# A change to a kernel

A Trainium2 kernel in raw Bass. Each change is traced through the code before it is run; then its result is given, and at the end why.

## The kernel

This version passes the check below. Parts that the changes do not touch are left out, as marked.

~~~python
from contextlib import ExitStack
import concourse.bass as bass
from concourse import mybir
F32 = mybir.dt.float32
F32R = mybir.dt.float32r
BF16 = mybir.dt.bfloat16
I32 = mybir.dt.int32
U16 = mybir.dt.uint16
ALU = mybir.AluOpType
ACT = mybir.ActivationFunctionType
AX = mybir.AxisListType
P = 128
SUB = 4
SLOTS = 4
HOTS = 3
SUM_HOTS = 3
TURNS = 2
W = 22
QUAD = 32
EPS = 1e-5
COUNT_MAX = 4096
PREP_SPANS = 4
PREP_KEYS = 11
PREP_OFFS = 15
PREP_ALL = 17
def gnn_kernel(nc, x, src, dst, edge, Wm, bm, Wu, bu, gamma, beta, W1, b1, W2, b2, eps, out):
    N, D = x.shape
    E = edge.shape[0]
    HID = W1.shape[1]
    NT = -(-N // P)
    NP = NT * P
    TAIL = N - (NT - 1) * P
    FC = D // P
    KC = HID // P
    GE = SUB * P
    NG = -(-E // GE)
    ETAIL = E - (NG - 1) * GE
    GP = NG + 1
    HB = NT
    KW = HB * W
    AW = NP + W
    SWD = NP + QUAD
    QS = [(0, 512), (512, 512), (1024, 256)]
    NQ = len(QS)
    WU_ORDER = list(range(FC, 2 * FC)) + list(range(FC))
    assert ETAIL % 2 == 0 and ETAIL <= GE // 2 and D == GE and FC == 4 and sum(n for _, n in QS) == NP
    assert len(QS) == 3 and QS[2][1] * 2 == 512 and KW <= 256 and NT == 10
    EAGER = 2
    COUNTED = [min(NG, (4 * (n + 1) + 2) // 3) for n in range(NG)]
    COUNTS = [list(range(COUNTED[n - 1] if n else 0, COUNTED[n])) for n in range(NG)]
    FULL = COUNTED.index(NG)
    H0_AT = list(range(2, 2 + NT))
    T_AT = [4, 5, 6, 10, 11, 15, 16, 20, 21, 25]
    U_AT = [7, 12, 17, 22, 27, 32, 37, 42, 47, 52]
    HH_AT = [FULL - 3 + b for b in range(NT)]
    ASIDE = {n: ("product", EAGER + n) for n in range(FC + 1 - EAGER)}
    ASIDE |= {T_AT[b]: ("transpose", b) for b in range(NT)} | {U_AT[b]: ("u1", b) for b in range(NT)}
    ASIDE_ORDER = [("product", k) for k in range(EAGER)] + [ASIDE[n] for n in sorted(ASIDE)]
    ASIDE_BANK = {what: 6 + n % 2 for n, what in enumerate(ASIDE_ORDER)}
    GEN_AT = 29
    SMALL_AT = 16
    assert len(ASIDE) == FC + 1 - EAGER + 2 * NT and U_AT[-1] + 2 < FULL and GEN_AT not in ASIDE and GEN_AT - 1 not in ASIDE
    EARLY = FULL + 1
    FOLD_AT = FULL + 1
    CONV_AT = FULL + 1
    PIECE_AT = FULL + 2
    DEG_AT = PIECE_AT + 6
    HAS_AT = DEG_AT + 1
    OUT_AT = PIECE_AT + NT
    PIECES = [(q, c) for q in range(NQ) for c in range(NT)]
    IN_LOOP = NG - PIECE_AT
    assert IN_LOOP <= 2 * NT and HAS_AT + NT <= NG and DEG_AT < OUT_AT
    DEG_BANK = 2
    CHUNK_BANK = [0, 1, 4, 5]
    at = [-(-nc.sbuf_base // 64) * 64]
    def place(name, shape, dt, offset=None):
        size = mybir.dt.size(dt)
        for n in shape[1:]:
            size *= n
        if offset is None:
            offset = at[0]
            at[0] += -(-size // 32) * 32
        return nc.alloc_sbuf_tensor_at(name, shape, dt, offset=offset), offset
    X, x_at = place("X", [P, NT, D], F32)
    Hl, _ = place("Hl", [P, NT, D], F32R, x_at)
    Hh, _ = place("Hh", [P, NT, D], F32R)
    U, u_at = place("U", [P, NT, D], F32)
    A16, a16_at = place("A16", [P, HB, AW], U16)
    aggT, agg_at = place("aggT", [P, FC, SWD], F32)
    Wu1T, w1_at = place("Wu1T", [P, FC, D], F32)
    CT, _ = place("CT", [P, FC, D], F32)
    W1s, _ = place("W1s", [P, FC, HID], F32, w1_at)
# ... lines 93 to 99 left out
    TB = 3
    xt = [place(f"xt{i}", [P, D], F32, w1_at + i * 2048)[0] for i in range(TB)]
    PAIRS = -(-NG // 2)
# ... lines 103 to 111 left out
    AR, _ = place("AR", [P, NT, NP], F32R, stream_at)
    hid, _ = place("hid", [P, KC, NP], F32, stream_at)
    assert stream_at + NT * NP * 4 <= arc_at + NT * 256 * 4
    oneS = [place("oneS0", [P, 2, 2, P, 2], BF16)[0]]
    g_names = ["dst_f", "valid", "big", "hi_f", "srel", "lo_f", "key", "tmp"]
# ... lines 117 to 122 left out
    oneS += [place(f"oneS{s}", [P, 2, 2, P, 2], BF16, sources_at + (s - 1) * P * 16)[0] for s in range(1, HOTS)]
    assert sources_at + (HOTS - 1) * P * 16 <= arc_at + NT * 512 * 4
    genE, _ = place("genE", [P, SUB, D], F32, arc_at)
    idx_at = -(-at[0] // 32) * 32
# ... lines 127 to 136 left out
    idxT["hit"], _ = place("T_hit", [P, SUB, GP], F32, gen_at + SUB * P * 8)
    assert SUB * P * 8 + SUB * GP * 4 <= TB * 2048
    iotaF, _ = place("iotaF", [P, P], F32)
    iotaP, _ = place("iotaP", [P, 256, 2], BF16)
    ident, _ = place("ident", [P, P], F32)
    gammaB, _ = place("gammaB", [P, D], F32)
    buB, bu_at = place("buB", [P, D], F32)
    betaB, _ = place("betaB", [P, D], F32, bu_at)
    cbB, cb_at = place("cbB", [P, D], F32)
# ... lines 146 to 161 left out
    nunc, _ = place("nunc", [1, 2], I32)
    stats, _ = place("stats", [P, NT, 6], F32)
    mv, _ = place("mv", [P, NT, 2], F32)
    mv2, _ = place("mv2", [P, NT, 2], F32)
    ve, _ = place("ve", [P, NT], F32)
    ve2, _ = place("ve2", [P, NT], F32)
    rs, _ = place("rs", [P, NT], F32)
# ... lines 169 to 174 left out
    has, _ = place("has", [P, NT], F32)
    assert at[0] <= nc.sbuf_usable_end, at[0] - nc.sbuf_usable_end
    ctx = ExitStack()
    with ctx:
        ps = ctx.enter_context(nc.psum_tensor("ps", [P, 8, 512], F32))
        def sem(name):
            return ctx.enter_context(nc.semaphore(name))
        add_step = sem("add_step")
        agg_done = sem("agg_done")
        banks_zero = sem("banks_zero")
        bm_in = sem("bm_in")
        bmB_done = sem("bmB_done")
        bu_in = sem("bu_in")
        c_mm = sem("c_mm")
        cb_done = sem("cb_done")
        centered = sem("centered")
        consts = sem("consts")
        conv = sem("conv")
        counts_done = sem("counts_done")
        deg_mm = sem("deg_mm")
        counts_zero = sem("counts_zero")
        ct_done = sem("ct_done")
        ct_mm = sem("ct_mm")
        deg_step = sem("deg_step")
        eps_ready = sem("eps_ready")
# ... lines 200 to 233 left out
        late_in = sem("late_in")
        ln0 = sem("ln0")
        low0_ready = sem("low0_ready")
        most_ready = sem("most_ready")
# ... lines 238 to 265 left out
        u1_done = sem("u1_done")
        u1_mm = sem("u1_mm")
        ve1_ready = sem("ve1_ready")
        ve2_ready = sem("ve2_ready")
        ve_ready = sem("ve_ready")
# ... lines 271 to 289 left out
        TP = ETAIL // 2
        GEN = NG * (1 + HB)
        @block.sync
        def _(sp):
# ... lines 294 to 299 left out
            for n in range(NG):
# ... lines 301 to 311 left out
                if n == SLOTS - 1:
                    sp.dma_start(buB[:], bu.rearrange("(a d) -> a d", a=1).broadcast_to([P, D])).then_inc(bu_in, 16)
                if n == SMALL_AT:
                    sp.dma_start(b1C[:], b1.rearrange("(k p) -> p k", p=P), allow_slow_non_contiguous=True).then_inc(small_in, 16)
                if n == SMALL_AT + 4:
                    sp.dma_start(epsC[:], eps.rearrange("(a d) -> a d", a=1).broadcast_to([P, 1])).then_inc(small_in, 16)
                if n == SMALL_AT + 8:
                    sp.dma_start(gammaB[:], gamma.rearrange("(a d) -> a d", a=1).broadcast_to([P, D])).then_inc(late_in, 16)
                if n == GEN_AT + 2:
                    sp.wait_ge(prep, PREP_ALL)
                    uncovered = sp.value_load(nunc[0:1, 0:1], min_val=0, max_val=2 * E)
                    with sp.If(uncovered > 0):
                        sp.wait_ge(gen_turned, 2)
                        with sp.Fori(0, NT) as b:
                            with sp.Fori(0, NG - 1) as g:
                                sp.wait_ge(gen_mm, b * GEN + g + 1)
                                sp.dma_start(genE[:].rearrange("p (h j) d -> p h j d", h=2),
                                             edge_g[bass.ds(g, 1)].rearrange("g p h j d -> (g p) h j d")).then_inc(gen_ea_in, 16)
                            sp.wait_ge(gen_mm, b * GEN + NG)
                            sp.dma_start(genE[0:TP, 0:2, :], edge_tail).then_inc(gen_ea_in, 16)
                        sp.nop()
            sp.wait_ge(u1_done, NT)
            sp.dma_start(betaB[:], beta.rearrange("(a d) -> a d", a=1).broadcast_to([P, D])).then_inc(late_in, 16)
            sp.wait_ge(deg_step, 3 + NT)
            sp.dma_start(b2B[:], b2.rearrange("(a d) -> a d", a=1).broadcast_to([P, D])).then_inc(late_in, 16)
            sp.wait_ge(most_ready, 2)
            def load_x(b):
                if b >= TB:
                    sp.wait_ge(x1_ready, b - TB + 1)
                rows = P if b < NT - 1 else TAIL
                sp.dma_start(xt[b % TB][0:rows, :], x[b * P:b * P + rows, :]).then_inc(xt_in[b % TB], 16)
            for b in range(NT):
                load_x(b)
            sp.wait_ge(x1_ready, NT)
# ... lines 346 to 356 left out
        def _(pool):
# ... lines 358 to 368 left out
            pool.wait_ge(consts, 3)
            pool.wait_ge(ve_ready, 1)
            nc.gpsimd.tensor_tensor(rs0[:], ve[:], mhalf[:], ALU.pow).then_inc(rs_ready, 1)
            def low_h0(b):
                pool.wait_ge(hi0_ready, b + 1)
                pool.wait_ge(hT_mm, b + 1)
                nc.gpsimd.tensor_tensor(Hl[:, b, :], X[:, b, :], Hh[:, b, :].bitcast(F32), ALU.subtract).then_inc(low0_ready, 1)
            def add_sums_of(n):
                _, loaded = nc.values_load_multi_w_load_instructions(
                    offrow[0:1, n * 4:n * 4 + 2].bitcast(I32), engines=(mybir.EngineType.Pool,), min_val=0, max_val=(NP << 16) - 1,
                    skip_runtime_bounds_check_because="a pair of least indices of nodes")
                for half, first in enumerate((loaded[0] & 0xFFFF, loaded[0] >> 16)):
                    first = nc.s_assert_within(first, 0, NP - 1, skip_runtime_bounds_check_because="each is the least of indices of nodes")
                    cols = aggT[:, :, bass.ds(first, W)]
                    if half == 0:
                        pool.wait_ge(turned_out, n + 1)
                    if n > 0 or half > 0:
                        pool.wait_ge(early_step, n * 2 + half)
                    sums = turned_sums[n % TURNS][:].rearrange("p (f q) -> p f q", f=FC)[:, :, half * QUAD:half * QUAD + W]
                    nc.gpsimd.tensor_tensor(cols, sums, cols, ALU.add).then_inc(early_step, 1)
# ... lines 389 to 399 left out
            for k in range(NT + 1):
                if k < NT:
                    pool.wait_ge(ve1_ready, k + 1)
                    nc.gpsimd.tensor_tensor(rs[:, k:k + 1], ve[:, k:k + 1], mhalf[:, 0:1], ALU.pow).then_inc(rs1_ready, 1)
                if k > 0:
                    b = k - 1
# ... lines 406 to 417 left out
        def _(act):
# ... lines 419 to 421 left out
            def wuT(n):
                k = WU_ORDER[n]
                act.wait_ge(wuT_mm, n + 1)
                nc.scalar.copy(Wu1T[:, k, :] if k < FC else Wu2T[:, k - FC, :], ps[:, 6 + n % 2, :]).then_inc(wuT_done, 1)
            def product_out(k):
                act.wait_ge(ct_mm, k + 1)
                nc.scalar.copy(CT[:, k, :], ps[:, ASIDE_BANK["product", k], :]).then_inc(ct_done, 1)
            def zero_counts(first, last):
                words = A16[:, first:last, :].bitcast(F32)
                nc.scalar.activation(words, iotaF[:, 0:1].rearrange("p (a b) -> p a b", a=1).broadcast_to(list(words.shape)), ACT.Copy,
                                     scale=0.0).then_inc(counts_zero, 1)
            act.wait_ge(consts, 1)
# ... lines 434 to 437 left out
            def packed_copy(n):
                act.wait_ge(sums_done, n + 1)
                if n >= TURNS:
                    act.wait_ge(turned, n - TURNS + 1)
                nc.scalar.copy(packed_sums[n % TURNS][:], ps[:, n % 2, 0:D // 2]).then_inc(packed_out, 1)
            def turned_copy(n):
                act.wait_ge(turned, n + 1)
                if n >= TURNS:
                    act.wait_ge(early_step, (n - TURNS + 1) * 2)
                nc.scalar.copy(turned_sums[n % TURNS][:], ps[:, 2 + n % 2, 0:D // 2]).then_inc(turned_out, 1)
            def h0(b):
                if b == 0:
                    act.wait_ge(nb_ready, 1)
                nc.scalar.activation(X[:, b, :], X[:, b, :], ACT.Relu, bias=nb0[:, b:b + 1], scale=rs0[:, b:b + 1]).then_inc(h0_ready, 1)
            def transposed_h0(b):
                act.wait_ge(hT_mm, b + 1)
                nc.scalar.copy(U[:, b, :], ps[:, ASIDE_BANK["transpose", b], :]).then_inc(hT_done, 1)
            def high_h0(b):
                act.wait_ge(h0_ready, b + 1)
                nc.scalar.copy(Hh[:, b, :], X[:, b, :]).then_inc(hi0_ready, 1)
            def piece_conv(i):
                q, c = PIECES[i]
                if i == 0:
                    act.wait_ge(add_step, 2 * NG)
                if q == 1:
                    act.wait_ge(piece_mm, c + 1)
                if q == 2:
                    act.wait_ge(piece_mm, 2 * NT)
                start, cols = QS[q]
                nc.scalar.copy((ARd if q == 2 else ARc)[:, c, :], A16[:, c, start:start + cols]).then_inc(piece_ready, 1)
            product_out(0)
            act.wait_ge(prep, PREP_OFFS)
            act.dma_start(offrow[:].rearrange("a (g k) -> a g k", k=4), offs[0:NG, :]).then_inc(offs_in, 16)
            nc.scalar.activation(aggT[:], iotaF[:, 0:1].rearrange("p (a b) -> p a b", a=1).broadcast_to([P, FC, SWD]), ACT.Copy, scale=0.0).then_inc(sums_zero, 1)
            for k in range(1, EAGER):
                product_out(k)
            for n in range(NG):
                if n < EARLY:
                    packed_copy(n)
                if 0 < n <= EARLY:
                    turned_copy(n - 1)
                if n - 1 in ASIDE:
                    kind, k = ASIDE[n - 1]
                    if kind == "product" and k < FC:
                        product_out(k)
                    elif kind == "transpose":
                        transposed_h0(k)
                for b in range(NT):
                    if H0_AT[b] == n:
                        h0(b)
                    if HH_AT[b] == n:
                        high_h0(b)
                if CONV_AT <= n < CONV_AT + 2 * NT:
# ... lines 491 to 494 left out
            nc.scalar.activation(warm[:], onesF[:], ACT.Gelu).then_inc(eps_ready, 1)
            for i in range(NG - CONV_AT, len(PIECES)):
                piece_conv(i)
            act.wait_ge(most_ready, 2)
# ... lines 499 to 501 left out
            with act.If(large > COUNT_MAX):
                for c in range(NT):
                    ins = nc.scalar.copy(AR[:, c, :], A16[:, c, 0:NP])
                ins.then_inc(extra_conv, 1)
                act.wait_ge(extra_add, NQ)
            def full_conv(c):
                nc.scalar.copy(AR[:, c, :], A16[:, c, 0:NP]).then_inc(conv, 1)
            def h0_again(b):
                act.wait_ge(xt_in[b % TB], 16 * (b // TB + 1))
                if b >= TB:
                    act.wait_ge(o_sum, b - TB + 1)
                nc.scalar.activation(h0t[b % TB][:], xt[b % TB][:], ACT.Relu, bias=nb0[:, b:b + 1], scale=rs0[:, b:b + 1]).then_inc(h0t_ready, 1)
            def gelu(b):
                act.wait_ge(t_ready, b + 1)
                nc.scalar.activation(tt[b % TB][:], tt[b % TB][:], ACT.Gelu).then_inc(g_ready, 1)
            def h1(b):
                act.wait_ge(nb2_ready, b + 1)
                act.wait_ge(piece_mm, 2 * NT + b + 1)
                nc.scalar.activation(X[:, b, :], U[:, b, :], ACT.Relu, bias=nb[:, b:b + 1], scale=rs2[:, b:b + 1]).then_inc(h1_ready, 1)
            def h1_high(b):
                act.wait_ge(h1_ready, b + 1)
                nc.scalar.copy(Hh[:, b, :], X[:, b, :]).then_inc(hi1_ready, 1)
            def h1T(b):
                act.wait_ge(h1T_mm, b + 1)
                act.wait_ge(c_mm, b + 1)
                nc.scalar.activation(aggT[:, :, b * P:(b + 1) * P], ps[:, 6 + b % 2, :].rearrange("p (f n) -> p f n", f=FC),
                                     ACT.Copy, scale=eps1[:, 0:1]).then_inc(h1T_done, 1)
# ... lines 529 to 541 left out
            def hidden(start, cols, n):
                for k in range(KC):
                    act.wait_ge(hid_mm, n * KC + k + 1)
                    nc.scalar.activation(hid[:, k, bass.ds(start, cols)], ps[:, CHUNK_BANK[k % 4], 0:cols], ACT.Relu,
                                         bias=b1C[:, k:k + 1]).then_inc(hid_done, 1)
# ... lines 547 to 550 left out
        def _(dve):
            V = nc.vector
            count = [0]
            def step(ins):
                count[0] += 1
                ins.then_inc(prep, 1)
                dve.wait_ge(prep, count[0])
            V.memset(ps[:, 0:2, 0:256], 0.0).then_inc(banks_zero, 1)
            dve.wait_ge(consts, 2)
            V.tensor_scalar(ident[:], iotaF[:], pid[:, 0:1], None, ALU.is_equal).then_inc(ident_ready, 1)
            dve.wait_ge(idx_in, 64)
            G = slice(0, NG)
            def halves(t):
                return t[G, :].rearrange("g (h p) -> g h p", h=2)
# ... lines 565 to 583 left out
            def index_table(q, name):
                dve.wait_ge(idxT_mm, q + 1)
                turned_table = ps[:, 2 + q, 0:SUB * GP].rearrange("p (j g) -> p j g", j=SUB)[:, :, 0:NG]
                if name == "srel":
                    V.tensor_copy(idxT[name][:, :, 0:NG], turned_table).then_inc(idxT_done, 1)
                else:
                    V.tensor_copy(pairT[name][:, 0:NG].rearrange("p g h j -> p (h j) g"), turned_table).then_inc(idxT_done, 1)
                dve.wait_ge(idxT_done, q + 1)
            def sums_hots(n):
                if n >= SUM_HOTS:
                    dve.wait_ge(sums_done, n - SUM_HOTS + 1)
                n1 = idxT["srel"][:, :, n:n + 1].broadcast_to([P, SUB, W])
                V.tensor_tensor(oneD[n % SUM_HOTS][:], iotaF[:, 0:W].rearrange("p (a n) -> p a n", a=1).broadcast_to([P, SUB, W]), n1,
                                ALU.is_equal).then_inc(hotD_ready, 1)
            def pair_hots(p, hot, width, name, ready):
                if p >= HOTS:
                    dve.wait_ge(counts_done, 2 * (p - HOTS + 1))
                groups = min(2, NG - 2 * p)
                halves_of = 2 * groups
                iota = iotaP[:, 0:width].rearrange("p (a c) j -> p a c j", a=1).broadcast_to([P, halves_of, width, 2])
                mine = pairT[name][:, 2 * p:2 * p + groups].rearrange("p g h (a j) -> p (g h) a j", a=1).broadcast_to([P, halves_of, width, 2])
                V.tensor_tensor(hot[p % HOTS][:, 0:groups].rearrange("p g h c j -> p (g h) c j"), iota, mine, ALU.is_equal).then_inc(ready, 1)
            def key_hots(p):
                pair_hots(p, oneK, KW, "key", hotK_ready)
            def source_hots(p):
                pair_hots(p, oneS, P, "lo", hotS_ready)
            def offsets(n):
                _, loaded = nc.values_load_multi_w_load_instructions(
                    offrow[0:1, n * 4:n * 4 + 2].bitcast(I32), engines=(mybir.EngineType.DVE,), min_val=0, max_val=(NP << 16) - 1,
                    skip_runtime_bounds_check_because="a pair of least indices of nodes")
                return [nc.s_assert_within(first, 0, NP - 1, skip_runtime_bounds_check_because="each is the least of indices of nodes")
                        for first in (loaded[0] & 0xFFFF, loaded[0] >> 16)]
            def add_counts(m, half, first):
                cols = A16[:, :, bass.ds(first, W)]
                if half == 0:
                    dve.wait_ge(counts_done, m + 1)
                if m > 0 or half > 0:
                    dve.wait_ge(add_step, m * 2 + half)
                V.tensor_tensor(cols, ps[:, 4 + m % 2, half * KW:(half + 1) * KW].rearrange("p (h w) -> p h w", w=W), cols, ALU.add).then_inc(add_step, 1)
            def turn_blocks(n):
                dve.wait_ge(sums_done, n + 1)
                if n < TURNS + EARLY:
                    dve.wait_ge(early_step, (n - TURNS + 1) * 2)
                else:
                    dve.wait_ge(sum_step, (n - TURNS + 1 - EARLY) * 2)
                V.transpose(turned_sums[n % TURNS][:], ps[:, n % 2, 0:D // 2]).then_inc(blocks_turned, 1)
            def add_sums_of(n, half, first):
                cols = aggT[:, :, bass.ds(first, W)]
                if half == 0:
                    dve.wait_ge(blocks_turned, n + 1 - EARLY)
                if n == EARLY and half == 0:
                    dve.wait_ge(early_step, 2 * EARLY)
                else:
                    dve.wait_ge(sum_step, (n - EARLY) * 2 + half)
                sums = turned_sums[n % TURNS][:].rearrange("p (h k w) -> p h k w", h=2, w=QUAD)[:, half, :, 0:W]
                V.tensor_tensor(cols, sums, cols, ALU.add).then_inc(sum_step, 1)
            def bias_out():
                dve.wait_ge(ct_mm, FC + 1)
                V.tensor_copy(cbB[:], ps[:, ASIDE_BANK["product", FC], :]).then_inc(cb_done, 1)
            def u1(b):
                if b == 0:
                    dve.wait_ge(bu_in, 16)
                dve.wait_ge(u1_mm, b + 1)
                V.tensor_tensor(U[:, b, :], ps[:, ASIDE_BANK["u1", b], :], buB[:], ALU.add).then_inc(u1_done, 1)
            def fold(c):
                if c > 1:
                    dve.wait_ge(fold_step, c - 1)
                here = A16[:, c, 0:NP]
                if c == 1:
                    dve.wait_ge(add_step, 2 * NG)
                    dve.wait_ge(u1_mm, NT)
                before = A16[:, 0, 0:NP] if c == 1 else acc[:]
                V.tensor_tensor(Dsum[:] if c == HB - 1 else acc[:], before, here, ALU.add).then_inc(fold_step, 1)
            def degrees():
                dve.wait_ge(deg_mm, 1)
                V.tensor_reduce(most1_f[0:1, 0:1], ps[0:1, DEG_BANK, 256:256 + P], AX.X, ALU.max).then_inc(most_ready, 1)
                dve.wait_ge(most_ready, 1)
                V.tensor_copy(most1[0:1, 0:1], most1_f[0:1, 0:1]).then_inc(most_ready, 1)
                V.tensor_scalar(degs[:], ps[:, DEG_BANK, 384:384 + NT], 1.0, None, ALU.max).then_inc(deg_step, 1)
                V.tensor_scalar(has[:], ps[:, DEG_BANK, 384:384 + NT], 1.0, None, ALU.min).then_inc(deg_step, 1)
                dve.wait_ge(deg_step, 2)
                V.reciprocal(rdeg[:], degs[:]).then_inc(deg_step, 1)
            def has_bias(b):
                if b == 0:
                    dve.wait_ge(deg_step, 3)
                    dve.wait_ge(u1_done, NT)
                    dve.wait_ge(cb_done, 1)
                V.scalar_tensor_tensor(U[:, b, :], cbB[:], has[:, b:b + 1], U[:, b, :], ALU.mult, ALU.add).then_inc(deg_step, 1)
            def piece_out(q, f):
                start, cols = QS[q]
                part = aggT[:, f, start:start + cols]
                V.tensor_tensor(part, ps[:, 4 + f, 0:cols], part, ALU.add).then_inc(agg_done, 1)
            index_table(0, "srel")
            for n in range(SUM_HOTS):
                sums_hots(n)
            dve.wait_ge(consts, 6)
            index_table(1, "key")
            key_hots(0)
            index_table(2, "lo")
            source_hots(0)
            for p in range(1, HOTS - 1):
                key_hots(p)
                source_hots(p)
            dve.wait_ge(x_in, 32)
            for b in range(NT):
                V.bn_stats(stats[:, b, :], X[:, b, :]).then_inc(ln0, 1)
            dve.wait_ge(ln0, NT)
            for b in range(NT):
                V.bn_aggr(mv[:, b, :], stats[:, b, :]).then_inc(ln0, 1)
            dve.wait_ge(ln0, 2 * NT)
            V.tensor_scalar(ve[:], mv[:, :, 1], EPS, None, ALU.add).then_inc(ve_ready, 1)
            dve.wait_ge(offs_in, 16)
            step(V.tensor_reduce(nunc_f[0:1, 0:1], offrow[:].rearrange("a (g k) -> a k g", k=4)[:, 2, :], AX.X, ALU.add))
            step(V.tensor_copy(nunc[0:1, 0:1], nunc_f[0:1, 0:1]))
            assert count[0] == PREP_ALL
            dve.wait_ge(counts_zero, 2)
            count_first, sum_first = offsets(0), None
            for n in range(NG):
                if n > EARLY:
                    turn_blocks(n - 1)
                    sum_first = offsets(n - 1)
                if n > 0 and n - 1 + SUM_HOTS < NG:
                    sums_hots(n - 1 + SUM_HOTS)
                for m in COUNTS[n]:
                    first = count_first
                    add_counts(m, 0, first[0])
                    ahead = m // 2 + HOTS - 1
                    if m % 2 == 0 and ahead < PAIRS:
                        key_hots(ahead)
                    elif ahead < PAIRS:
                        source_hots(ahead)
                    if m + 1 < NG:
                        count_first = offsets(m + 1)
                    add_counts(m, 1, first[1])
                if n == OUT_AT:
                    dve.wait_ge(piece_mm, NT)
                    dve.wait_ge(sum_step, (n - 1 - EARLY) * 2)
                    for f in range(FC):
                        piece_out(0, f)
                    dve.wait_ge(agg_done, FC)
                if n > EARLY:
                    for half in range(2):
                        add_sums_of(n - 1, half, sum_first[half])
                if n == 2:
                    dve.wait_ge(rs_ready, 1)
                    V.scalar_tensor_tensor(nb0[:], mv[:, :, 0], -1.0, rs0[:], ALU.mult, ALU.mult).then_inc(nb_ready, 1)
                if n - 1 in ASIDE:
                    kind, k = ASIDE[n - 1]
                    if kind == "product" and k == FC:
                        bias_out()
                if n - 2 in U_AT:
                    u1(U_AT.index(n - 2))
                for c in range(1, HB):
                    if FOLD_AT + (c - 1) // 2 == n:
                        fold(c)
                if n == FOLD_AT + HB // 2:
                    dve.wait_ge(fold_step, HB - 1)
                    V.tensor_reduce(most[:], Dsum[:], AX.X, ALU.max).then_inc(fold_step, 1)
                if n == DEG_AT:
                    degrees()
                if HAS_AT <= n < HAS_AT + NT:
                    has_bias(n - HAS_AT)
                if n == GEN_AT:
                    dve.wait_ge(add_step, COUNTED[n] * 2)
                    uncovered = dve.value_load(nunc[0:1, 0:1], min_val=0, max_val=2 * E)
                    with dve.If(uncovered > 0):
                        dve.wait_ge(early_step, n * 2)
                        V.tensor_scalar(valid[G, :], dst_f[G, :], 1.0, None, ALU.add).then_inc(gen_prep, 1)
                        V.memset(idxT["hit"][:], 0.0).then_inc(gen_out, 1)
                        dve.wait_ge(gen_prep, 1)
                        V.tensor_tensor(big[G, :], valid[G, :], big[G, :], ALU.mult).then_inc(gen_prep, 1)
                        dve.wait_ge(gen_prep, 2)
                        V.tensor_scalar(big[G, :], big[G, :], 1.0, None, ALU.subtract).then_inc(gen_prep, 1)
                        for q, name in enumerate(("hi", "dE")):
                            dve.wait_ge(gen_turned, q + 1)
# ... lines 759 to 763 left out
                        with dve.Fori(0, NT) as b:
                            with dve.Fori(0, NG) as g:
                                dve.wait_ge(gen_mm, b * GEN + g + 1)
                                for j in range(SUB):
                                    last = V.tensor_scalar(genD[:, j, :], iotaF[:], idxT["dE"][:, j, bass.ds(g, 1)], None, ALU.is_equal)
                                last.then_inc(gen_hot, 1)
                                dve.wait_ge(gen_mm, b * GEN + g + 2)
# ... lines 771 to 773 left out
                            with dve.Fori(0, HB) as h:
                                V.tensor_scalar(idxT["hit"][:, :, 0:NG], idxT["hi"][:, :, 0:NG], 0.0, None, ALU.is_equal).then_inc(gen_step, 1)
                                with dve.Fori(0, NG) as g:
                                    dve.wait_ge(gen_step, b * (2 * HB + 2) + h * 2 + 1)
                                    dve.wait_ge(gen_mm, b * GEN + NG + h * NG + g + 1)
                                    for j in range(SUB):
                                        V.tensor_scalar(genS[:, j, :], iotaP[:, 0:P, 0], idxT["lo"][:, j, bass.ds(g, 1)], None, ALU.is_equal)
                                        last = V.tensor_scalar(genK[:, j, :], iotaP[:, 0:P, 0], idxT["dE"][:, j, bass.ds(g, 1)],
                                                               idxT["hit"][:, j, bass.ds(g, 1)], ALU.is_equal, ALU.mult)
# ... lines 783 to 786 left out
                                    dve.wait_ge(gen_add, b * GEN + NG + h * NG + g + 1)
                                V.tensor_scalar(idxT["hi"][:, :, 0:NG], idxT["hi"][:, :, 0:NG], -1.0, None, ALU.add).then_inc(gen_step, 1)
                                dve.wait_ge(gen_step, b * (2 * HB + 2) + h * 2 + 2)
                            V.tensor_scalar(idxT["hi"][:, :, 0:NG], idxT["hi"][:, :, 0:NG], float(HB), None, ALU.add).then_inc(gen_step, 1)
                            V.tensor_scalar(idxT["dE"][:, :, 0:NG], idxT["dE"][:, :, 0:NG], float(-P), None, ALU.add).then_inc(gen_step, 1)
                            dve.wait_ge(gen_step, (b + 1) * (2 * HB + 2))
                        V.nop()
# ... lines 794 to 818 left out
            with dve.If(large > COUNT_MAX):
                dve.wait_ge(extra_conv, 1)
                extra(0)
            def packed(first):
                return ps[:, first:first + 2, :].rearrange("p k (g n) -> p (k g) n", g=2)
            def add_sums(products, start):
                part = aggT[:, :, start:start + products.shape[-1]]
                return V.tensor_tensor(part, products, part, ALU.add)
            def update(b):
                dve.wait_ge(c_mm, b + 1)
                V.scalar_tensor_tensor(tt[b % TB][:], ps[:, 2 + b % 2, :], rdeg[:, b:b + 1], U[:, b, :], ALU.mult, ALU.add).then_inc(t_ready, 1)
            def add_h0(b):
                dve.wait_ge(g_ready, b + 1)
                dve.wait_ge(h0t_ready, b + 1)
                V.tensor_tensor(tt[b % TB][:], tt[b % TB][:], h0t[b % TB][:], ALU.add).then_inc(o_sum, 1)
            def o_moments(b):
                dve.wait_ge(o_sum, b + 1)
                V.bn_stats(stats[:, b, :], tt[b % TB][:]).then_inc(o_stats, 1)
            def o_moments2(b):
                dve.wait_ge(o_stats, b + 1)
                V.bn_aggr(mv[:, b, :], stats[:, b, :]).then_inc(o_aggr, 1)
            def o_variance(b):
                dve.wait_ge(o_aggr, b + 1)
                V.tensor_scalar(ve[:, b:b + 1], mv[:, b, 1:2], EPS, None, ALU.add).then_inc(ve1_ready, 1)
            def center(b):
                dve.wait_ge(o_aggr, b + 1)
                V.scalar_tensor_tensor(tt[b % TB][:], tt[b % TB][:], mv[:, b, 0:1], gammaB[:], ALU.subtract, ALU.mult).then_inc(centered, 1)
            def add_beta(b):
                dve.wait_ge(h0t_ready, b + 1)
                V.tensor_tensor(xt[b % TB][:], xt[b % TB][:], betaB[:], ALU.add).then_inc(xb_ready, 1)
            def add_x(b):
                dve.wait_ge(centered, b + 1)
                dve.wait_ge(rs1_ready, b + 1)
                dve.wait_ge(xb_ready, b + 1)
                V.scalar_tensor_tensor(U[:, b, :], tt[b % TB][:], rs[:, b:b + 1], xt[b % TB][:], ALU.mult, ALU.add).then_inc(x1_ready, 1)
            def x1_moments(b):
                dve.wait_ge(x1_ready, b + 1)
                V.bn_stats(stats[:, b, :], U[:, b, :]).then_inc(x1_stats, 1)
            def x1_moments2(b):
                dve.wait_ge(x1_stats, b + 1)
                V.bn_aggr(mv2[:, b, :], stats[:, b, :]).then_inc(x1_aggr, 1)
            def x1_variance(b):
                dve.wait_ge(x1_aggr, b + 1)
                V.tensor_scalar(ve2[:, b:b + 1], mv2[:, b, 1:2], EPS, None, ALU.add).then_inc(ve2_ready, 1)
            def shift(b):
                dve.wait_ge(rs2_ready, b + 1)
                V.scalar_tensor_tensor(nb[:, b:b + 1], mv2[:, b, 0:1], -1.0, rs2[:, b:b + 1], ALU.mult, ALU.mult).then_inc(nb2_ready, 1)
            def low_h1(b):
                dve.wait_ge(hi1_ready, b + 1)
                dve.wait_ge(h1T_mm, b + 1)
                V.tensor_tensor(Hl[:, b, :], X[:, b, :], Hh[:, b, :].bitcast(F32), ALU.subtract).then_inc(split1, 1)
            dve.wait_ge(late_in, 48)
            dve.wait_ge(deg_step, 3 + NT)
            STEPS = [(update, 0), (center, 2), (add_h0, 1), (add_x, 2), (o_moments, 1), (shift, 3), (x1_moments, 2), (add_beta, 1), (o_moments2, 1),
# ... lines 873 to 900 left out
        def _(pe):
            T = nc.tensor
            pe.wait_ge(ident_ready, 1)
            def transpose_wu(n):
                k = WU_ORDER[n]
                for o in range(FC):
                    last = T.transpose(ps[:, 6 + n % 2, o * P:(o + 1) * P], WuN[:, o, k * P:(k + 1) * P], ident[:])
                last.then_inc(wuT_mm, 1)
            for n in range(2 * FC):
                if n == 0 or n == FC // 2:
                    pe.wait_ge(wu2_in[n // (FC // 2)], 16)
                if n == FC:
# ... lines 913 to 916 left out
            def product(k):
                if k < 2:
                    pe.wait_ge(wuT_done, 2 * FC - 1 + k)
                if k == FC:
                    pe.wait_ge(bmB_done, 1)
                for m in range(FC):
                    last = T.matmul(ps[:, ASIDE_BANK["product", k], :], WmN[:, m, k * P:(k + 1) * P] if k < FC else bmB[:, m, :], Wu2T[:, m, :],
                                    start=m == 0, stop=m == FC - 1)
                last.then_inc(ct_mm, 1)
            def transpose_indices(mine, to, ready):
                for j in range(SUB):
                    cols = slice((j // 2) * (GE // 2) + j % 2, (j // 2 + 1) * (GE // 2), 2)
                    last = T.transpose(ps[:, to, j * GP:j * GP + NG], mine[0:NG, cols], ident[0:NG, 0:NG])
                last.then_inc(ready, 1)
            pe.wait_ge(wm_in, 16)
            product(0)
            pe.wait_ge(prep, PREP_KEYS)
            for q, mine in enumerate((srel, key, lo_f)):
                transpose_indices(mine, 2 + q, idxT_mm)
            for k in range(1, EAGER):
                product(k)
            pe.wait_ge(idxT_done, 3)
            pe.wait_ge(banks_zero, 1)
            def sums(n):
                s, h = n % SLOTS, n % SUM_HOTS
                pe.wait_ge(hotD_ready, n + 1)
                pe.wait_ge(ea_in[s], 16 * (n // SLOTS + 1))
                if 2 <= n < EARLY + 2:
                    pe.wait_ge(packed_out, n - 1)
                elif n >= 2:
                    pe.wait_ge(blocks_turned, n - 1 - EARLY)
                if n < EARLY:
                    for j in range(2):
# ... lines 950 to 965 left out
            def counts(m):
                sources, keys = [t[m // 2 % HOTS][:, m % 2] for t in (oneS, oneK)]
                pe.wait_ge(hotK_ready, m // 2 + 1)
                pe.wait_ge(hotS_ready, m // 2 + 1)
                if m >= 2:
                    pe.wait_ge(add_step, (m - 1) * 2)
                for j in range(SUB):
                    last = T.matmul(ps[:, 4 + m % 2, (j // 2) * KW:(j // 2 + 1) * KW], sources[:, j // 2, :, j % 2], keys[:, j // 2, :, j % 2],
                                    start=j % 2 == 0, stop=j % 2 == 1)
                last.then_inc(counts_done, 1)
            def turn(n):
                pe.wait_ge(packed_out, n + 1)
                if n >= 2:
                    pe.wait_ge(turned_out, n - 1)
                for c in range(2):
                    last = T.transpose(ps[:, 2 + n % 2, c * P:(c + 1) * P], packed_sums[n % TURNS][:, c * P:(c + 1) * P], ident[:])
                last.then_inc(turned, 1)
            def degree_products():
                pe.wait_ge(fold_step, HB)
                T.transpose(ps[0:1, DEG_BANK, 256:256 + P], most[:], ident[:])
                for d in range(NT):
                    last = T.matmul(ps[:, DEG_BANK, 384 + d:385 + d], Dsum[:, d * P:(d + 1) * P], onesF[:, 0:1], start=True, stop=True)
                last.then_inc(deg_mm, 1)
            def transpose_h0(b):
                pe.wait_ge(h0_ready, b + 1)
                for f in range(FC):
                    last = T.transpose(ps[:, ASIDE_BANK["transpose", b], f * P:(f + 1) * P], X[:, b, f * P:(f + 1) * P], ident[:])
                last.then_inc(hT_mm, 1)
            def u1(b, first):
                pe.wait_ge(hT_done, b + 1)
                for f in range(first, first + 2):
                    last = T.matmul(ps[:, ASIDE_BANK["u1", b], :], U[:, b, f * P:(f + 1) * P], Wu1T[:, f, :], start=f == 0, stop=f == FC - 1)
                if first == 2:
                    last.then_inc(u1_mm, 1)
            def bank_free(what):
                kind, k = what
                if kind == "product" and k < FC:
                    pe.wait_ge(ct_done, k + 1)
                elif kind == "product":
                    pe.wait_ge(cb_done, 1)
                elif kind == "transpose":
                    pe.wait_ge(hT_done, k + 1)
                else:
                    pe.wait_ge(u1_done, k + 1)
            def aside(kind, k):
                order = ASIDE_ORDER.index((kind, k))
                if order >= 2:
                    bank_free(ASIDE_ORDER[order - 2])
                if kind == "product":
                    product(k)
                elif kind == "transpose":
                    transpose_h0(k)
                else:
                    u1(k, 0)
            def bank(chunk, f, cols):
                if chunk == "A":
                    return ps[:, CHUNK_BANK[f], 0:cols]
                first = {"B": 2, "C": 6, "E": 2, "D": 0}[chunk]
                return ps[:, first + f // 2, (f % 2) * 256:(f % 2) * 256 + cols]
            NODES = {"A": QS[0], "D": QS[2], "E": QS[2], "B": (QS[1][0], 256), "C": (QS[1][0] + 256, 256)}
            def piece(i):
                q, c = PIECES[i]
                if c == 0 and q == 0:
                    for what in ASIDE_ORDER[-2:]:
                        bank_free(what)
                if q == 0:
                    pe.wait_ge(low0_ready, c + 1)
                if c == 0 and q == 2:
                    pe.wait_ge(sum_step, 2 * (NG - EARLY))
                pe.wait_ge(piece_ready, i + 1)
                start, cols = QS[q]
                for f in range(FC):
                    rows = slice(f * P, (f + 1) * P)
                    if c == 0 and q == 0 and f < 2:
                        pe.wait_ge(add_step, 2 * NG)
                    if c == 0 and q == 1:
                        pe.wait_ge(agg_done, f + 1)
                    to = bank("D", f, cols) if q == 2 else ps[:, 4 + f, 0:cols]
                    here = (ARd if q == 2 else ARc)[:, c, :]
                    T.matmul(to, Hh[:, c, rows], here, start=c == 0 and (q < 2 or f % 2 == 0), stop=False)
                    last = T.matmul(to, Hl[:, c, rows], here, start=False, stop=c == NT - 1 and (q < 2 or f % 2 == 1))
                last.then_inc(piece_mm, 1)
            for n in range(NG):
                sums(n)
                if 0 < n <= EARLY:
                    turn(n - 1)
                if n == DEG_AT - 1:
                    degree_products()
                for m in COUNTS[n]:
                    counts(m)
                if n - 1 in U_AT:
                    u1(U_AT.index(n - 1), 2)
                if n in ASIDE:
                    aside(*ASIDE[n])
                if n == GEN_AT:
                    pe.wait_ge(prep, PREP_ALL)
                    uncovered = pe.value_load(nunc[0:1, 0:1], min_val=0, max_val=2 * E)
                    with pe.If(uncovered > 0):
                        for what in ASIDE_ORDER[:ASIDE_ORDER.index(ASIDE[max(k for k in ASIDE if k < GEN_AT)]) + 1][-2:]:
                            bank_free(what)
                        pe.wait_ge(gen_prep, 3)
                        for q, mine in enumerate((hi_f, big)):
                            transpose_indices(mine, 6 + q, gen_turned)
                        pe.wait_ge(gen_out, 3)
# ... lines 1070 to 1107 left out
            def times_A(b, chunk):
                pe.wait_ge(split1, b + 1)
                pe.wait_ge(conv, b + 1)
                start, cols = NODES[chunk]
                for f in range(FC):
                    to, rows = bank(chunk, f, cols), slice(f * P, (f + 1) * P)
                    T.matmul(to, Hh[:, b, rows], AR[:, b, start:start + cols], start=b == 0 and (cols == 512 or f % 2 == 0), stop=False)
                    last = T.matmul(to, Hl[:, b, rows], AR[:, b, start:start + cols], start=False, stop=b == NT - 1 and (cols == 512 or f % 2 == 1))
                return last
            def transpose_h1(b):
                pe.wait_ge(h1_ready, b + 1)
                if b >= 2:
                    pe.wait_ge(h1T_done, b - 1)
                for f in range(FC):
                    last = T.transpose(ps[:, 6 + b % 2, f * P:(f + 1) * P], X[:, b, f * P:(f + 1) * P], ident[:])
                last.then_inc(h1T_mm, 1)
# ... lines 1124 to 1138 left out
            def late(count):
                for _ in range(count):
                    piece(late_pieces.pop(0))
# ... lines 1142 to 1179 left out
            def hidden(start, cols, n):
                for k in range(KC):
                    pe.wait_ge(hid_done, n * KC + k + 1)
                    for f in range(FC):
                        last = T.matmul(ps[:, CHUNK_BANK[k % 4], 0:cols], W1s[:, f, k * P:(k + 1) * P], aggT[:, f, bass.ds(start, cols)],
                                        start=f == 0, stop=f == FC - 1)
                    last.then_inc(hid_mm, 1)
# ... lines 1187 to 1199 left out
_INS = ['x', 'src', 'dst', 'edge_attr_512', 'L0_gnn_Wm', 'L0_gnn_bm', 'L0_gnn_Wu', 'L0_gnn_bu', 'L0_gnn_gamma',
        'L0_gnn_beta', 'L1_gnn_W1', 'L1_gnn_b1', 'L1_gnn_W2', 'L1_gnn_b2', 'L1_gnn_eps']
_OUTS = [((1250, 512), 'float32')]
def kernel(**inputs):
# ... lines 1204 to 1209 left out
    for name in _INS:
        a = _np.ascontiguousarray(inputs[name])
        arrays[f"in_{name}_dram"] = a
        args.append(nc.dram_tensor(f"in_{name}_dram", a.shape, _mybir.dt.from_np(a.dtype), kind="ExternalInput").ap())
    for i, (shape, dtype) in enumerate(_OUTS):
        dt = _mybir.dt.from_np(_np.dtype(dtype))
        args.append(nc.dram_tensor(f"out_{i}_dram", shape, dt, kind="ExternalOutput").ap())
# ... lines 1217 to 1220 left out
~~~

## The check

Each version is built for the chip and then run in the instruction-level simulator with its race detector on. The run must end, and the outputs must be finite and agree with the reference within bounds. A version can fail by a data race, a semaphore race, a deadlock, NaN or inf, wrong values, a read of memory that it has not written, or a refusal by the build. The simulator fills memory that was never written with NaN and refuses most reads of bytes that still belong to an earlier tile.

## Change 1, to the kernel above

~~~diff
--- before.py
+++ after.py
@@ -45,27 +45,31 @@
     WU_ORDER = list(range(FC, 2 * FC)) + list(range(FC))
     assert ETAIL % 2 == 0 and ETAIL <= GE // 2 and D == GE and FC == 4 and sum(n for _, n in QS) == NP
     assert len(QS) == 3 and QS[2][1] * 2 == 512 and KW <= 256 and NT == 10
-    EAGER = 2
+    EAGER = FC - 1
+    MOMENTS = [4, 7, NT]
     COUNTED = [min(NG, (4 * (n + 1) + 2) // 3) for n in range(NG)]
     COUNTS = [list(range(COUNTED[n - 1] if n else 0, COUNTED[n])) for n in range(NG)]
     FULL = COUNTED.index(NG)
     H0_AT = list(range(2, 2 + NT))
-    T_AT = [4, 5, 6, 10, 11, 15, 16, 20, 21, 25]
-    U_AT = [7, 12, 17, 22, 27, 32, 37, 42, 47, 52]
-    HH_AT = [FULL - 3 + b for b in range(NT)]
+    T_AT = [4, 5, 6] + list(range(9, 9 + 6 * (NT - 3), 6))
+    QUARTERS = [n for n in range(7, FULL) if len(COUNTS[n]) == 1 or (n % 6 == 0 and 6 < n < 48)]
+    U_AT = [QUARTERS[b * FC:(b + 1) * FC] for b in range(NT)]
+    HH_AT = [FULL - 2, FULL] + [FULL + 2 + b for b in range(NT - 2)]
     ASIDE = {n: ("product", EAGER + n) for n in range(FC + 1 - EAGER)}
-    ASIDE |= {T_AT[b]: ("transpose", b) for b in range(NT)} | {U_AT[b]: ("u1", b) for b in range(NT)}
+    ASIDE |= {T_AT[b]: ("transpose", b) for b in range(NT)} | {U_AT[b][0]: ("u1", b) for b in range(NT)}
     ASIDE_ORDER = [("product", k) for k in range(EAGER)] + [ASIDE[n] for n in sorted(ASIDE)]
     ASIDE_BANK = {what: 6 + n % 2 for n, what in enumerate(ASIDE_ORDER)}
-    GEN_AT = 29
+    GEN_AT = U_AT[4][FC - 1]
     SMALL_AT = 16
-    assert len(ASIDE) == FC + 1 - EAGER + 2 * NT and U_AT[-1] + 2 < FULL and GEN_AT not in ASIDE and GEN_AT - 1 not in ASIDE
+    assert len(ASIDE) == FC + 1 - EAGER + 2 * NT and len(QUARTERS) == FC * NT and QUARTERS[-1] < FULL and GEN_AT + 1 == U_AT[5][0]
+    assert all(T_AT[b] + 2 <= U_AT[b][0] for b in range(NT)) and GEN_AT not in ASIDE
     EARLY = FULL + 1
     FOLD_AT = FULL + 1
     CONV_AT = FULL + 1
     PIECE_AT = FULL + 2
     DEG_AT = PIECE_AT + 6
     HAS_AT = DEG_AT + 1
+    BIAS_AT = DEG_AT - 1
     OUT_AT = PIECE_AT + NT
     PIECES = [(q, c) for q in range(NQ) for c in range(NT)]
     IN_LOOP = NG - PIECE_AT
@@ -184,6 +188,7 @@
         banks_zero = sem("banks_zero")
         bm_in = sem("bm_in")
         bmB_done = sem("bmB_done")
+        bu_added = sem("bu_added")
         bu_in = sem("bu_in")
         c_mm = sem("c_mm")
         cb_done = sem("cb_done")
@@ -330,7 +335,7 @@
                             sp.wait_ge(gen_mm, b * GEN + NG)
                             sp.dma_start(genE[0:TP, 0:2, :], edge_tail).then_inc(gen_ea_in, 16)
                         sp.nop()
-            sp.wait_ge(u1_done, NT)
+            sp.wait_ge(bu_added, NT)
             sp.dma_start(betaB[:], beta.rearrange("(a d) -> a d", a=1).broadcast_to([P, D])).then_inc(late_in, 16)
             sp.wait_ge(deg_step, 3 + NT)
             sp.dma_start(b2B[:], b2.rearrange("(a d) -> a d", a=1).broadcast_to([P, D])).then_inc(late_in, 16)
@@ -452,6 +457,9 @@
             def transposed_h0(b):
                 act.wait_ge(hT_mm, b + 1)
                 nc.scalar.copy(U[:, b, :], ps[:, ASIDE_BANK["transpose", b], :]).then_inc(hT_done, 1)
+            def u1_out(b):
+                act.wait_ge(u1_mm, b + 1)
+                nc.scalar.copy(U[:, b, :], ps[:, ASIDE_BANK["u1", b], :]).then_inc(u1_done, 1)
             def high_h0(b):
                 act.wait_ge(h0_ready, b + 1)
                 nc.scalar.copy(Hh[:, b, :], X[:, b, :]).then_inc(hi0_ready, 1)
@@ -472,6 +480,9 @@
             for k in range(1, EAGER):
                 product_out(k)
             for n in range(NG):
+                for b in range(NT):
+                    if U_AT[b][FC - 1] == n - 1:
+                        u1_out(b)
                 if n < EARLY:
                     packed_copy(n)
                 if 0 < n <= EARLY:
@@ -640,11 +651,11 @@
             def bias_out():
                 dve.wait_ge(ct_mm, FC + 1)
                 V.tensor_copy(cbB[:], ps[:, ASIDE_BANK["product", FC], :]).then_inc(cb_done, 1)
-            def u1(b):
+            def add_bias(b):
                 if b == 0:
                     dve.wait_ge(bu_in, 16)
-                dve.wait_ge(u1_mm, b + 1)
-                V.tensor_tensor(U[:, b, :], ps[:, ASIDE_BANK["u1", b], :], buB[:], ALU.add).then_inc(u1_done, 1)
+                    dve.wait_ge(u1_done, NT)
+                V.tensor_tensor(U[:, b, :], U[:, b, :], buB[:], ALU.add).then_inc(bu_added, 1)
             def fold(c):
                 if c > 1:
                     dve.wait_ge(fold_step, c - 1)
@@ -666,8 +677,8 @@
             def has_bias(b):
                 if b == 0:
                     dve.wait_ge(deg_step, 3)
-                    dve.wait_ge(u1_done, NT)
                     dve.wait_ge(cb_done, 1)
+                dve.wait_ge(bu_added, b + 1)
                 V.scalar_tensor_tensor(U[:, b, :], cbB[:], has[:, b:b + 1], U[:, b, :], ALU.mult, ALU.add).then_inc(deg_step, 1)
             def piece_out(q, f):
                 start, cols = QS[q]
@@ -684,14 +695,17 @@
             for p in range(1, HOTS - 1):
                 key_hots(p)
                 source_hots(p)
+            def x_moments(first, last):
+                for b in range(first, last):
+                    V.bn_stats(stats[:, b, :], X[:, b, :]).then_inc(ln0, 1)
+            def x_variances():
+                dve.wait_ge(ln0, NT)
+                for b in range(NT):
+                    V.bn_aggr(mv[:, b, :], stats[:, b, :]).then_inc(ln0, 1)
+                dve.wait_ge(ln0, 2 * NT)
+                V.tensor_scalar(ve[:], mv[:, :, 1], EPS, None, ALU.add).then_inc(ve_ready, 1)
             dve.wait_ge(x_in, 32)
-            for b in range(NT):
-                V.bn_stats(stats[:, b, :], X[:, b, :]).then_inc(ln0, 1)
-            dve.wait_ge(ln0, NT)
-            for b in range(NT):
-                V.bn_aggr(mv[:, b, :], stats[:, b, :]).then_inc(ln0, 1)
-            dve.wait_ge(ln0, 2 * NT)
-            V.tensor_scalar(ve[:], mv[:, :, 1], EPS, None, ALU.add).then_inc(ve_ready, 1)
+            x_moments(0, MOMENTS[0])
             dve.wait_ge(offs_in, 16)
             step(V.tensor_reduce(nunc_f[0:1, 0:1], offrow[:].rearrange("a (g k) -> a k g", k=4)[:, 2, :], AX.X, ALU.add))
             step(V.tensor_copy(nunc[0:1, 0:1], nunc_f[0:1, 0:1]))
@@ -724,6 +738,10 @@
                 if n > EARLY:
                     for half in range(2):
                         add_sums_of(n - 1, half, sum_first[half])
+                if n < 2:
+                    x_moments(MOMENTS[n], MOMENTS[n + 1])
+                if n == 1:
+                    x_variances()
                 if n == 2:
                     dve.wait_ge(rs_ready, 1)
                     V.scalar_tensor_tensor(nb0[:], mv[:, :, 0], -1.0, rs0[:], ALU.mult, ALU.mult).then_inc(nb_ready, 1)
@@ -731,8 +749,6 @@
                     kind, k = ASIDE[n - 1]
                     if kind == "product" and k == FC:
                         bias_out()
-                if n - 2 in U_AT:
-                    u1(U_AT.index(n - 2))
                 for c in range(1, HB):
                     if FOLD_AT + (c - 1) // 2 == n:
                         fold(c)
@@ -741,6 +757,8 @@
                     V.tensor_reduce(most[:], Dsum[:], AX.X, ALU.max).then_inc(fold_step, 1)
                 if n == DEG_AT:
                     degrees()
+                if BIAS_AT <= n < BIAS_AT + NT:
+                    add_bias(n - BIAS_AT)
                 if HAS_AT <= n < HAS_AT + NT:
                     has_bias(n - HAS_AT)
                 if n == GEN_AT:
@@ -934,6 +952,8 @@
             for q, mine in enumerate((srel, key, lo_f)):
                 transpose_indices(mine, 2 + q, idxT_mm)
             for k in range(1, EAGER):
+                if k >= 2:
+                    pe.wait_ge(ct_done, k - 1)
                 product(k)
             pe.wait_ge(idxT_done, 3)
             pe.wait_ge(banks_zero, 1)
@@ -991,12 +1011,11 @@
                 for f in range(FC):
                     last = T.transpose(ps[:, ASIDE_BANK["transpose", b], f * P:(f + 1) * P], X[:, b, f * P:(f + 1) * P], ident[:])
                 last.then_inc(hT_mm, 1)
-            def u1(b, first):
+            def u1(b, f):
                 pe.wait_ge(hT_done, b + 1)
-                for f in range(first, first + 2):
-                    last = T.matmul(ps[:, ASIDE_BANK["u1", b], :], U[:, b, f * P:(f + 1) * P], Wu1T[:, f, :], start=f == 0, stop=f == FC - 1)
-                if first == 2:
-                    last.then_inc(u1_mm, 1)
+                quarter = T.matmul(ps[:, ASIDE_BANK["u1", b], :], U[:, b, f * P:(f + 1) * P], Wu1T[:, f, :], start=f == 0, stop=f == FC - 1)
+                if f == FC - 1:
+                    quarter.then_inc(u1_mm, 1)
             def bank_free(what):
                 kind, k = what
                 if kind == "product" and k < FC:
@@ -1053,8 +1072,10 @@
                     degree_products()
                 for m in COUNTS[n]:
                     counts(m)
-                if n - 1 in U_AT:
-                    u1(U_AT.index(n - 1), 2)
+                for b in range(NT):
+                    for f in range(1, FC):
+                        if U_AT[b][f] == n:
+                            u1(b, f)
                 if n in ASIDE:
                     aside(*ASIDE[n])
                 if n == GEN_AT:
~~~

### Trace

1. The hunks in order.
   - Schedule: `EAGER` 2→3, new `MOMENTS`, `T_AT`, four-entry `U_AT[b]`, `HH_AT`, `GEN_AT`, `BIAS_AT`; banks 6 and 7 are reassigned.
   - New semaphore `bu_added`; the SP wait before the `betaB` load moves to it.
   - ACT: `u1_out` copies PSUM to `U` and increments `u1_done`.
   - DVE: `u1` becomes `add_bias`, SBUF to SBUF; `has_bias` waits on `bu_added`.
   - DVE: `bn_stats`/`bn_aggr` move partly into loop trips 0 and 1.
   - PE: a `ct_done` wait for the third eager product; `u1` issues one matmul per call.

2. Constants. `COUNTED[n] = (4n+6)//3` gives 2, 3, 4, 6, 7, 8, 10, so `COUNTS[n]` has two entries when n%3==0. `QUARTERS` must have 40 entries: n%3≠0 from 7, plus 12, 18, 24, 30, 36, 42. Thirty-four non-multiples end at 56, so FULL is 57 or 58. E is not printed; NG=79 gives FULL=58 and fits the other asserts: PIECE_AT=60, IN_LOOP=19, HAS_AT=67 with 77≤79. It is used below; FULL=57 only shifts the late trips by one.
   The groups are 7,8,10,11 | 12,13,14,16 | 17,18,19,20 | 22–25 | 26,28,29,30 | 31,32,34,35 | 36,37,38,40 | 41–44 | 46,47,49,50 | 52,53,55,56.
   `T_AT` = 4,5,6,9,15,21,27,33,39,45. Each T+2 is at most the group's start (45+2≤52). `GEN_AT`=30, 31 is U_AT[5][0], and 30 is not in `ASIDE`. Keys 0, 1, the T values and the starts are distinct: 22 = 2+20. The asserts hold.

3. Banks. The order is p0 p1 p2 p3 p4 t0 t1 t2 u0 t3 u1 t4 u2 t5 u3 u4 t6 u5 t7 u6 t8 u7 t9 u8 u9, alternating 6, 7. A u-group now stays open over several trips; does another item enter its bank meanwhile? u0 holds bank 6 over trips 7–11, and t3 (trip 9) takes 7. u4 holds 7 over 26–30, and t6 (27) takes 6. u8 takes 7, u9 takes 6. Each new item waits `bank_free(ASIDE_ORDER[order - 2])`, the previous owner of the same bank. Only f=0 has `start`. The PSUM page of the Trainium skill confines the cleared bits to the written bank, so t3's transposes do not disturb u0's partial sum.

4. Eager products. p0 in bank 6 waits `wuT_done` 7 and p1 in bank 7 waits 8, covering the last two Wu copies. p2 returns to bank 6: `pe.wait_ge(ct_done, k - 1)` is 1, satisfied by `product_out(0)`. p3 (trip 0, bank 7) waits ct_done 2; p4 (trip 1, bank 6) waits ct_done 3. ACT issues product_out(1) and (2) before its loop and p3's copy in trip 1. Could ACT's `prep` wait block this? The prep increments are DVE's, and DVE needs only `idxT_mm` from PE, issued before p1. No cycle. bias_out moves to DVE trip 2 and waits ct_mm 5, from PE trip 1; t1 then waits `cb_done`.

5. `u1_out` on ACT runs at trips 12, 17, 21, 26, 31, 36, 41, 45, 51, 57, at the head of the trip. Can it deadlock with PE? PE trip 17 starts with sums(17) and turn(16), needing packed_out 17 from ACT trip 16; then u2 waits `u1_done` 2, from ACT trip 17's head, which needs u1_mm 2 from PE trip 16. ACT trip n only needs PE trip n-1 there, so progress holds. u4 (ACT trip 31) is the tight one: the gen block in PE trip 30 does `bank_free` of u4 and t6, needing u1_done 5. ACT finishes trip 30 with sums_done 31 and turned 30, both issued before the gen block, and then copies. It closes.

6. `U` hazards. transposed_h0(b) writes `U[:, b, :]`; the quarters read it after `hT_done`; u1_out overwrites it after u1_mm, incremented by the f=3 matmul. The TensorE page of the Trainium skill says matmuls complete in program order, so all four reads are over. The bank's next writer waits `u1_done`. Piece 0 uses banks 4–7 and waits u8 and u9, i.e. u1_done 10 at ACT trip 57, before PE trip 60.

7. `add_bias` runs at DVE trips 65–74, has_bias at 67–76. add_bias(0) waits `bu_in` 16 and `u1_done` 10. has_bias(b) waits `bu_added` b+1, issued two trips earlier, so the same-engine read after write has a semaphore. All operands are fp32 SBUF starting at partition 0. `deg_step` still reaches 3+NT. `betaB` aliases `buB`; SP now waits `bu_added` 10, after the last buB read, and by then SP's edge loads have been issued, so DVE's loop trips do not depend on this later SP point.

8. Moments. x_moments covers 0–4, 4–7, 7–10; `x_variances` at trip 1 waits ln0 10, then 20, then signals ve_ready. Pool waits ve_ready before rs0, and DVE trip 2 waits rs_ready. Does DVE reach x_variances without Pool's later work? Trip 1 add_counts(2) needs PE counts(2): hots, add_step 2, and before it packed_out 1, none from add_sums_of. The aside p4 with `bmB_done` comes after counts(2), so it cannot hold it. The `counts_zero` wait now precedes ve_ready; the printed increment is in ACT's `zero_counts`, whose calls are left out. ACT trip 2 runs packed_copy(2) and turned_copy(1) before h0(0) waits nb_ready, while DVE trip 2 needs counts(3) from PE trip 2, which needs packed_out 2 from ACT trip 1. No cycle. X is overwritten by h0 only after nb_ready, after all bn_stats.

9. High parts. `HH_AT` = 56, 58, 60–67. PE piece c at trip 60+c (c=2 at 62) waits low0_ready, which waits hi0_ready. ACT trips 60–67 do no copy that needs later PE work; piece_conv for q=0 waits only add_step. Pool's call sites for low_h0 are left out, but its waits guard it. Hh is written no earlier than before (56 against 55).

10. Fold. `fold(1)` waits u1_mm 10, from PE trip 56, ahead of DVE trip 59. Early `wait_ge(x_in, 32)` still precedes all bn_stats. Gen block: COUNTED[30]=42, already added by DVE that trip; early_step 60 needs turned_copy(29) at ACT trip 30. SP trip 32 lies within the four slots of sums(30).

11. Weighing. No fault was followed to a failure. The riskiest new access is ACT's `U[:, b, :]` overwrite and PSUM read in `u1_out`, closed by `act.wait_ge(u1_mm, b + 1)` and by `pe.wait_ge(u1_done, k + 1)` for the bank. The residue is left-out lines that might use `counts_zero` or `u1_done` differently. The forecast is a pass.

Verdict before the run: it passes the check (chance of passing: 88 in 100).

### Result

The version passed the check.

## Why change 1 passed

A near version failed with a data race:

~~~text
PsumBankConflict: PSUM bank conflict (core 0): Activation READ(ps) and the earlier PE WRITE(ps) both use PSUM bank 6, partitions 0-31, and nothing orders them: the earlier instruction is PE instruction #53 and engine Activation is only synchronized with PE instructions through #36.
Prior Instruction I-5794 :  PE Matmult out=[dt.float32@ps_set+3072:[[4096, 128], [1, 512]]] in=[dt.float32@Wu2T_60_set:[[2048, 128], [1, 512]], dt.float32@WmN_61_set+256:[[2048, 128], [1, 128]]] start_tensor_calc=True stop_tensor_calc=False tile_size=(128, 128) tile_position=(0, 0) 
[cut]
~~~

From that version to this one:

~~~diff
--- before.py
+++ after.py
@@ -953,4 +953,6 @@
                 transpose_indices(mine, 2 + q, idxT_mm)
             for k in range(1, EAGER):
+                if k >= 2:
+                    pe.wait_ge(ct_done, k - 1)
                 product(k)
             pe.wait_ge(idxT_done, 3)
~~~

The easiest place to break is the larger `EAGER = FC - 1`. The eager list becomes three products. `ASIDE_BANK` alternates 6, 7, 6, so `product(2)` returns to the bank that `product_out(0)` reads on ACT. Before the change the third product ran through `aside`, whose `bank_free(ASIDE_ORDER[order - 2])` waited for `ct_done` 1. The eager loop calls `product(k)` directly and skips that wait. Here `pe.wait_ge(ct_done, k - 1)` replaces it: for k = 2 it waits for 1, which only the completed `product_out(0)` can supply.

The near version lacks those two lines. Its message names the pair: an Activation READ against a PE WRITE to bank 6, `start_tensor_calc=True`, with `WmN_61_set+256`, that is k = 2, m = 0. PE order gives 32 Wu transposes and 4 matmuls of `product(0)`, which is #36. Then come 12 index transposes and 4 matmuls of `product(1)`, so `product(2)` starts at #53. `product_out(0)` waits for `ct_mm` 1, which covers only through #36.

The Trainium skill's PSUM page agrees. The later items of `ASIDE_ORDER` pass through `aside` and wait in `bank_free`; `product(0)` and `product(1)` wait for `wuT_done`, and the first piece calls `bank_free` itself.

The trace in hindsight. The forecast was right. Step 4 decided it: bank 6 is reused by the third eager product and `ct_done` 1 orders it after `product_out(0)`. The near version's run confirms that this wait is needed. Step 11 named `u1_out` as the riskiest access, and its closing lines hold too. Recounted: 40 quarters, 22 entries in `ASIDE`, the bank sequence, and `u1_out` at trips 12 to 57. Steps 8, 9 and 10 rested partly on left-out lines: the calls of `zero_counts` and `low_h0`, the trip of each piece, and SP's slot waits. Step 2 assumed NG = 79. The pass settles those doubts for the simulator only, and only on the paths that these inputs took; a chip run is not run.

To carry over. When a change lengthens a prologue loop whose items alternate between two PSUM banks, check that the first item to return to a bank waits for the copy out of the earlier item, since the main loop's bank-free helper does not cover direct calls.
